# A change to a kernel

A Trainium2 kernel in raw Bass. Each change is traced through the code before it is run; then its result is given, and at the end why.

## The inputs

The reference program's inputs, by name, type and shape:

~~~text
L0_attn_x: float32 [8, 512, 512]
L0_attn_qkv_w: float32 [1536, 512]
L0_attn_qkv_norm_w: float32 [512]
L0_attn_proj_w: float32 [512, 512]
L0_attn_proj_norm_w: float32 [512]
L0_attn_norm_w: float32 [512]
L0_attn_s: float32 [16]
L0_ffn_W1: float32 [2048, 512]
L0_ffn_W2: float32 [512, 2048]
L0_ffn_W3: float32 [2048, 512]
~~~

## The kernel

This version passes the check below. Parts that the changes do not touch are left out, as marked.

~~~python
from contextlib import ExitStack
import numpy as np
import concourse.bass as bass
from concourse import mybir
ALU = mybir.AluOpType
ACT = mybir.ActivationFunctionType
AX = mybir.AxisListType
F32 = mybir.dt.float32
F16 = mybir.dt.float16
I32 = mybir.dt.int32
P = 128
EXPONENT = 0x7F800000
LN_EPS = 1e-5
RMS_EPS = float(np.finfo(np.float32).eps)
OUT_NORM_EPS = 1e-6
TINY = 1e-30
X_SCALE = 2.0 ** 11
W_SCALE = 2.0 ** 15
QKV_SCALE = 2.0 ** 6
SCORE_SCALE = 2.0 ** -20
def macaron_kernel(nc, x, qkv_w, qkv_norm_w, proj_w, proj_norm_w, norm_w, s, w1, w2, w3, out):
    B, T, D = x.shape
    H = w1.shape[0]
    HEADS = s.shape[0]
    HD = D // HEADS
    TT = T // P
    KT = D // P
    HT = H // P
    HG = P // HD
    GROUPS = HEADS // HG
    QKV_T = 3 * D // P
    PROJ_T = D // P
    QK_SCALE = float(HD) ** -0.5
    STAGES = 4
    FOURTHS = 4
    BUTTERFLIES = HT.bit_length() - 1
    assert (D, T, HG, QKV_T, PROJ_T, HT) == (512, 512, 4, 12, 4, 16)
    HID_SCALE = W_SCALE / D
    ctx = ExitStack()
    with ctx:
        def sb(name, shape, dt=F32):
            return ctx.enter_context(nc.sbuf_tensor(name, shape, dt))
        def sem(name):
            return ctx.enter_context(nc.semaphore(name))
# ... lines 45 to 54 left out
        qT = sb("qT", [P, T])
# ... lines 56 to 59 left out
        work = sb("work", [P, max(sum(sizes.values()), early_use)])
# ... lines 61 to 68 left out
        gate, hfull, qdec, flow = at["gate"], at["hfull"], at["qdec"], at["flow"]
        BLOCKS = 3
        qs = at["qs"].bitcast(F16).rearrange("p (h t) -> p h t", h=HG)
        ks = at["ks"].bitcast(F16).rearrange("p (h t) -> p h t", h=HG)
        kdec = at["kdec"].bitcast(F16).rearrange("p (a e) -> p a e", a=2)
        sc = at["sc"].bitcast(F16).rearrange("p (b a h t) -> p b a h t", b=2, a=2, h=HG)
        q_parts = sc[:, 0].rearrange("p a h t -> p a (h t)")
        k_parts = sc[:, 1].rearrange("p a h t -> p a (h t)")
        def values(buffer):
            return buffer.rearrange("p t d -> p (t d)").bitcast(F16).rearrange("p (t g a e) -> p t g a e", t=TT, g=GROUPS, a=2)
        state = at["state"].rearrange("p (c e) -> p c e", c=TT - 1)
# ... lines 80 to 128 left out
        def bank(name):
            return ctx.enter_context(nc.psum_tensor(name, [P, 512], F32))
# ... lines 131 to 145 left out
        q_hi, q_lo, q_dec = sem("q_hi"), sem("q_lo"), sem("q_dec")
        q_moved, k_moved = sem("q_moved"), sem("k_moved")
        k_hi, k_lo, kd_hi, kd_lo = sem("k_hi"), sem("k_lo"), sem("kd_hi"), sem("kd_lo")
# ... lines 149 to 165 left out
        def feed_forward(which, slots):
            steps = []
            for j in range(HT):
                steps += [("gate", j)] + slots.get(3 * j, []) + [("lin", j)] + slots.get(3 * j + 1, [])
                if j:
                    steps += [("down", j - 1)]
                steps += [("low", j)] + slots.get(3 * j + 2, [])
            return steps + [("down", HT - 1)] + slots.get(3 * HT, []) + [("resid", (which, t)) for t in range(TT)]
        def norm_steps(which):
            pre = [("stat", which)] + [("prep", (which, t)) for t in range(3)]
            tr0 = [("turn", (which, 0)), ("prep", (which, 3)), ("turn", (which, 1))]
            tr1 = [("turn", (which, 2)), ("turn", (which, 3))]
            return pre, tr0, tr1
        def add(slots, at, steps):
            slots.setdefault(at, []).extend(steps)
        def attention_slots(at):
            slots = {}
            pre, tr0, tr1 = norm_steps("qkv")
            add(slots, at, tr0)
            add(slots, at + 1, tr1)
            for t in range(TT):
                add(slots, at + 3 + t // 2, [("v", t)])
            at += 7
            for g in range(GROUPS):
                b = at + (3 + TT) * g
                add(slots, b - 3, [("q", g)])
                add(slots, b - 2, [("qlow", g), ("k", g)])
                add(slots, b - 1, [("klow", g), ("kturn", g)])
                add(slots, b, [("score", (g, 0)), ("kv", g)])
                add(slots, b + 1, [("score", (g, 1)), ("state", g)])
                for c in range(TT):
                    add(slots, b + 2 + c, [("pv", (g, c))] + ([("score", (g, c + 2))] if c < TT - 2 else []))
            at += (3 + TT) * (GROUPS - 1) + 1 + TT
            pre, tr0, tr1 = norm_steps("o")
            add(slots, at + 1, [("ostat", 0), ("ostat", 1)])
            add(slots, at + 3, [("ostat", 2), ("ostat", 3)])
            add(slots, at + 5, pre)
            add(slots, at + 7, tr0)
            add(slots, at + 8, tr1)
            add(slots, at + 9, [("proj", 0), ("proj", 1)])
            add(slots, at + 10, [("proj", 2), ("proj", 3)])
            pre, tr0, tr1 = norm_steps("ffn2")
            add(slots, at + 11, pre)
            add(slots, at + 13, tr0)
            add(slots, at + 14, tr1)
            assert at + 14 <= 3 * HT
            return slots
        def second_slots():
            slots = {}
            pre, tr0, tr1 = norm_steps("ffn1")
            add(slots, 10, pre)
            add(slots, 14, tr0)
            add(slots, 15, tr1)
            add(slots, 40, norm_steps("qkv")[0])
            return slots
        def last_attention_slots():
            slots = attention_slots(1)
            return {**slots, 0: norm_steps("qkv")[0]}
        def first_steps():
            pre, tr0, tr1 = norm_steps("ffn1")
            steps = [("wsum", 0), ("wsum", 1), pre[0], ("wscale", 0)] + pre[1:] + tr0
            steps += tr1 + [("wprep", 0), ("wprep", 1)]
            steps += [("wturn", 0), ("wprep", 2), ("wturn", 1), ("wprep", 3), ("wsum", 2), ("wsum", 3), ("wscale", 1)]
            flies = [(t, st) for t in range(KT) for st in range(BUTTERFLIES)]
            n_pre, n_tr0, n_tr1 = norm_steps("next")
            for j in range(HT):
                steps += [("gate", j)]
# ... lines 233 to 239 left out
                if j < HT - 1:
                    steps += [("wturn", 2 * j + 3)]
                if j < HT - 2:
                    steps += [("wprep", 2 * j + 5)]
                if j < HT - 4 and j % 2:
                    steps += [("wscale", (j + 3) // 2)]
                if 0 < j <= 2 * KT:
                    steps += [("w2sum", j - 1)]
                steps += [("fly", f) for f in flies[2 * j:2 * j + 2]]
                if j >= 3 and j % 3 == 0 and j <= 3 * FOURTHS:
                    steps += [("qsum", j // 3 - 1)]
                if j == HT - 3:
                    steps += [("wtop", 0), ("qmean", 0)]
                steps += [("low", j)]
            for j in range(HT + 1):
                if j < HT:
                    steps += [("w2turn", j)]
                if j:
                    steps += [("w2had", j - 1)]
            slots = {0: n_pre, 2: n_tr0, 3: n_tr1, 4: [("decay", 0)], 5: [("qscale", 0)], 6: [("qprep", 0), ("qscale", 1)]}
            for r in range(8):
                slots[7 + r] = [("qturn", r)]
                if r < 6:
                    slots[7 + r] = [("qscale", r + 2)] + slots[7 + r]
                if r < 7:
                    slots[7 + r] += [("qprep", r + 1)]
            for j in range(HT):
                steps += [("down", j)] + slots.get(j, [])
            return steps + [("resid", ("ffn1", t)) for t in range(TT)]
        FIRST = first_steps()
        WITH_ATTENTION = feed_forward("ffn1", attention_slots(0))
        SECOND = feed_forward("ffn2", second_slots())
        SECOND_WITH_ATTENTION = feed_forward("ffn2", last_attention_slots())
        LAST = feed_forward("ffn2", {})
        NORM = norm_steps("qkv")[0]
        def bank_use(step, arg):
            if step == "turn":
                return arg[1] % 2, 2
            if step == "v":
# ... lines 279 to 288 left out
        def count_uses(steps):
            fills, copies, uses, before = [0, 0], [0, 0], {}, {}
            for step, arg in steps:
                before[step, arg] = tuple(copies)
                use = bank_use(step, arg)
                if use:
                    uses[step, arg] = (use[0], fills[use[0]])
                    fills[use[0]] += 1
                    copies[use[0]] += use[1]
                elif step == "pv":
                    uses[step, arg] = uses["pv", (arg[0], 0)]
            return uses, before, tuple(fills), tuple(copies)
        USES = {id(x): count_uses(x) for x in (FIRST, WITH_ATTENTION, SECOND, SECOND_WITH_ATTENTION, LAST, NORM)}
        class Place:
            def __init__(self, steps, fills, copies, ffn=0, attn=0, norm=None, stats=None, block=0, loaded=0, x2=x2, y=yt, x=None):
                self.steps, self.ffn, self.attn, self.norm, self.stats = steps, ffn, attn, norm or {}, stats or {}
                self.uses, self.before, self.all_fills, self.all_copies = USES[id(steps)]
                self.fills, self.copies, self.x2, self.y = fills, copies, x2, y
                self.x, self.block, self.loaded = x, block, loaded
                self.which = "ffn1" if steps is FIRST or steps is WITH_ATTENTION else "ffn2"
            def filled(self, step, arg):
                b, n = self.uses[step, arg]
                return b, self.fills[b] + (n + 1)
            def copied(self, step, arg, b):
                return self.copies[b] + self.before[step, arg][b]
            def after(self):
                return ([a + n for a, n in zip(self.fills, self.all_fills)],
                        [a + n for a, n in zip(self.copies, self.all_copies)])
        def known_zero(v):
            return isinstance(v, int) and v <= 0
# ... lines 319 to 327 left out
            def first_of(i):
                before = i - 1
                m, m_ln = before * 4 + 2, before * 3 + 2
                a = Place(WITH_ATTENTION, [fills[b] + before * per_fill[b] for b in range(2)],
                          [copies[b] + before * per_copy[b] for b in range(2)], ffn=2 * i - 1, attn=before,
                          norm={"qkv": m, "o": m + 1, "ffn2": m + 2}, stats={"qkv": m_ln, "ffn2": m_ln + 1},
                          block=i, loaded=i)
                run(a)
                return a.after(), m + 2, m_ln + 1
# ... lines 337 to 346 left out
        def attention_buffers(place):
            return place.x or (place.x2, place.y)
        def norm_source(place, which):
            return {"ffn1": xin, "next": x_next, "qkv": x1}.get(which) or attention_buffers(place)[0]
        def norm_target(place, which):
            return xt if which in ("ffn1", "next") else attention_buffers(place)[1]
        def hidden(place, j):
            return first_hid[j] if place.steps is FIRST else hid[:, j % 2]
        block = ctx.enter_context(nc.Block())
        @block.sync
        def _(sp):
            def load_chunk(j):
                for m, mat in enumerate((w1, w3)):
                    sp.dma_start(stage[:, j % STAGES, m, :], mat[P * j:P * (j + 1), :]).then_inc(w_loaded[j % STAGES], 16)
            def load_quarter(q, dst, done):
                src = qkv_w[q * D:(q + 1) * D, :] if q < 3 else proj_w
                sp.dma_start(dst, src.rearrange("(c p) d -> p c d", p=P)).then_inc(done, 16)
            def load_w2(t):
                sp.dma_start(w2n[:, t, :], w2[P * t:P * (t + 1), :]).then_inc(w2_loaded[t], 16)
# ... lines 366 to 369 left out
            for j in range(STAGES, HT):
# ... lines 371 to 376 left out
                if j == 10:
                    sp.dma_start(x_next, x[1].rearrange("(t p) d -> p t d", p=P)).then_inc(x_next_loaded, 16)
                    for dst, src in ((qnw_row, qkv_norm_w), (nw_row, norm_w), (pw_row, proj_norm_w), (s_row, s)):
                        sp.dma_start(dst[:], src.rearrange("(a n) -> a n", a=1).partition_broadcast(P)).then_inc(rows_loaded, 16)
                if j >= 9 and j % 3 == 0:
                    q = j // 3 - 2
# ... lines 383 to 408 left out
            def link(ins):
                chain[0] += 1
                ins.then_inc(pool_chain, 1)
                pool.wait_ge(pool_chain, chain[0])
# ... lines 413 to 466 left out
                        nc.gpsimd.iota(tiny[:, 0:1], [[0, 1]], base=P, channel_multiplier=-1,
                                       allow_small_or_imprecise_dtypes=True).then_inc(decay_numbers, 1)
                        pool.wait_ge(decay_exp, 1)
                        nc.gpsimd.affine_select(out=mask[:], in_=mask[:], pattern=[[0, HEADS], [1, P]], compare_op=ALU.is_ge,
                                                fill=0.0, base=0, channel_multiplier=-1).then_inc(decay_exp, 1)
            program(pool, run)
        @block.scalar
        def _(act):
            act.wait_ge(pool_const, 1)
            nc.scalar.copy(ident16[:], ident[:]).then_inc(act_const, 1)
            act.wait_ge(dve_const, 1)
            squares = [(act_const, 1)]
            def sum_squares(v, out, done):
                act.wait_ge(*squares[-1])
                nc.scalar.activation(junk[:], v, ACT.Square, accum_out=out).then_inc(done, 1)
                squares.append((done, 1 + sum(1 for d, _ in squares if d is done)))
            def run(place):
                n = place.ffn
                for step, arg in place.steps:
                    if step == "wsum":
                        j = arg
                        act.wait_ge(w_loaded[j % STAGES], 32 * (j // STAGES + 1))
                        for m in range(2):
                            sum_squares(stage[:, j % STAGES, m, :], row_ss[:, j, m:m + 1], w_ss)
                    elif step == "w2sum":
# ... lines 492 to 501 left out
                    elif step == "w2turn":
# ... lines 503 to 507 left out
                        else:
                            act.wait_ge((hfull_ready, lo_ready)[j], HT)
                        nc.scalar.copy(w2c[j % 2], a_bank[b][:]).then_inc(a_free[b], 1)
                    elif step == "w2had":
                        j = arg
# ... lines 513 to 526 left out
                    elif step == "qscale":
                        act.wait_ge(q_scales, 1)
                        for r in (2 * arg, 2 * arg + 1):
                            act.wait_ge(wst_loaded[r // 4], 16)
                            part = 6 if r < QKV_T else 7
                            nc.scalar.activation(wst[:, r, :], wst[:, r, :], ACT.Copy, scale=tiny[:, part:part + 1]).then_inc(q_scaled, 1)
                    elif step == "gate":
                        j = arg
# ... lines 535 to 540 left out
                    elif step == "lin":
# ... lines 542 to 547 left out
                        elif j != 1 and not known_zero(n * (HT - 1) + max(j - 1, 0)):
                            act.wait_ge(d_step, n * (HT - 1) + max(j - 1, 0))
                        nc.scalar.copy(hidden(place, j)[:, 0, :], hfull).then_inc(hi_ready, 1)
                    elif step == "turn":
                        which, t = arg
# ... lines 553 to 555 left out
                                       a_bank[b][:].rearrange("p (k t) -> p k t", k=KT)).then_inc(a_free[b], 1)
                    elif step == "qturn":
                        b, fill = place.filled(step, arg)
                        act.wait_ge(a_ready[b], fill)
                        dst, r = (wqkv, 2 * arg) if 2 * arg < QKV_T else (wproj, 2 * arg - QKV_T)
                        nc.scalar.copy(dst[:, :, P * r:P * (r + 2)].rearrange("p k (a t) -> p a k t", a=2),
                                       a_bank16[b]).then_inc(a_free[b], 1)
                    elif step == "q":
                        b, fill = place.filled(step, arg)
                        act.wait_ge(a_ready[b], fill)
                        ag = place.attn * GROUPS + arg
                        if not known_zero(ag):
                            act.wait_ge(q_lo, ag)
                            act.wait_ge(q_dec, ag)
                        nc.scalar.mul(qT[:], a_bank[b][:], QKV_SCALE / X_SCALE).then_inc(a_free[b], 1)
                        act.wait_ge(a_free[b], place.copied(step, arg, b) + 1)
                        nc.scalar.copy(q_parts[:, 0, :], qT[:]).then_inc(q_hi, 1)
                    elif step == "k":
                        b, fill = place.filled(step, arg)
                        ag = place.attn * GROUPS + arg
                        act.wait_ge(a_ready[b], fill)
                        if not known_zero(ag):
                            act.wait_ge(sc_lo, TT * ag)
                        nc.scalar.mul(flow, a_bank[b][:], QKV_SCALE / X_SCALE).then_inc(a_free[b], 1)
                        act.wait_ge(a_free[b], place.copied(step, arg, b) + 1)
                        nc.scalar.copy(k_parts[:, 0, :], flow).then_inc(k_hi, 1)
                    elif step == "v":
                        t = arg
                        b, fill = place.filled(step, arg)
                        act.wait_ge(a_ready[b], fill)
                        if t == 0 and not known_zero(place.attn) and place.x is None:
                            act.wait_ge(y_stored, 16 * place.attn)
                        nc.scalar.mul(values(attention_buffers(place)[0])[:, t, :, 0, :],
                                      a_bank[b][:].rearrange("p (g e) -> p g e", g=GROUPS), QKV_SCALE / X_SCALE).then_inc(a_free[b], 1)
                    elif step == "kturn":
                        b, _ = place.filled(step, arg)
                        act.wait_ge(a_free[b], place.copied(step, arg, b) + 1)
                        nc.scalar.copy(kdec[:, 0, :], flow[:, 0:(TT - 1) * P]).then_inc(kd_hi, 1)
                    elif step == "score":
                        g, c = arg
                        b, _ = place.filled(step, arg)
                        act.wait_ge(a_free[b], place.copied(step, arg, b) + 1)
                        nc.scalar.copy(sc[:, c % 2, 0], flow.rearrange("p (h t) -> p h t", h=HG)).then_inc(sc_hi, 1)
                    elif step == "pv" and arg[1] == TT - 1:
                        g = arg[0]
# ... lines 601 to 606 left out
        @block.vector
        def _(dve):
            chain = [0]
            def link(ins):
                chain[0] += 1
                ins.then_inc(dve_chain, 1)
                dve.wait_ge(dve_chain, chain[0])
            def power(out, in_, flip):
                if flip:
                    return nc.vector.tensor_scalar(out.bitcast(I32), in_.bitcast(I32), EXPONENT, EXPONENT,
                                                   ALU.bitwise_and, ALU.bitwise_xor)
                return nc.vector.tensor_scalar(out.bitcast(I32), in_.bitcast(I32), EXPONENT, None, ALU.bitwise_and)
            def move(parts, dst, blocks, part):
                for i in blocks:
                    for h in range(HG):
                        ins = nc.vector.tensor_copy(dst[HD * i:HD * (i + 1), h, :], parts[HD * h:HD * (h + 1), part, :])
                return ins
            def inverse_norm(out, ss):
                link(nc.vector.tensor_scalar(out.bitcast(I32), ss.bitcast(I32), 24, None, ALU.logical_shift_right))
                return nc.vector.tensor_scalar(out.bitcast(I32), out.bitcast(I32), -float(1 << 23), float(189 << 23),
                                               ALU.mult, ALU.add)
            dve.wait_ge(pool_const, 4)
            ip, ij = junk[:, 2 * P:3 * P].bitcast(I32), junk[:, 3 * P:4 * P].bitcast(I32)
            link(nc.vector.tensor_tensor(ip, ip, ij, ALU.bitwise_and))
            for shift in (4, 2, 1):
                link(nc.vector.tensor_scalar(ij, ip, shift, None, ALU.logical_shift_right))
                link(nc.vector.tensor_tensor(ip, ip, ij, ALU.bitwise_xor))
            link(nc.vector.tensor_scalar(ip, ip, 1, None, ALU.bitwise_and))
# ... lines 635 to 640 left out
            def run(place):
                n, a = place.ffn, place.attn
                for step, arg in place.steps:
# ... lines 644 to 658 left out
                    elif step == "wturn":
                        j, m = divmod(arg, 2)
                        b, fill = place.filled(step, arg)
                        dst = (w1t, w3t)[m][:, :, :, P * j:P * (j + 1)]
                        dve.wait_ge(a_ready[b], fill)
                        dve.wait_ge(a_free[b], place.copied(step, arg, b) + 1)
                        nc.vector.tensor_tensor(dst[:, 1], a_bank[b][:].rearrange("p (k h) -> p k h", k=KT), dst[:, 0],
                                                ALU.subtract).then_inc(a_free[b], 1)
                    elif step == "wtop":
                        dve.wait_ge(w_sc, HT // 2)
                        link(nc.vector.tensor_tensor(f2[:], rows[:, 1, :, 0], rows[:, 1, :, 1], ALU.mult))
                        nc.vector.tensor_reduce(tops[:, 0:1], f2[:], AX.X, ALU.max)
                        dve.wait_ge(w2_ss, 4 * KT)
                        link(nc.vector.tensor_reduce(tiny[:, 11:11 + KT], ss2[:], AX.X, ALU.add))
                        nc.vector.tensor_reduce(tops[:, 1:2], tiny[:, 11:11 + KT], AX.X, ALU.max).then_inc(w2_tops, 1)
                        dve.wait_ge(w2_all, 1)
                        link(inverse_norm(tiny[:, 5:6], top_all[:, 1:2]))
                        link(power(tiny[:, 4:5], top_all[:, 0:1], True))
                        link(nc.vector.tensor_tensor(tiny[:, 5:6], tiny[:, 5:6], tiny[:, 4:5], ALU.mult))
                        link(nc.vector.tensor_scalar(tiny[:, 5:6], tiny[:, 5:6], 2.0 * HID_SCALE / 2.0 ** 6 * W_SCALE, None, ALU.mult))
                        nc.vector.tensor_scalar(f2[:], f2[:], tiny[:, 5:6], 0.25 / HID_SCALE, ALU.mult, ALU.mult).then_inc(w2_f, 1)
                        link(nc.vector.reciprocal(ffn_unscale[:], tiny[:, 5:6]))
                        link(nc.vector.tensor_scalar(ffn_unscale[:], ffn_unscale[:], 0.5 / float(np.sqrt(H)), None, ALU.mult))
                    elif step == "w2had":
                        j = arg
                        dve.wait_ge(w2_hi, j + 1)
                        nc.vector.scalar_tensor_tensor(out=w2t[:, 1, j, :], in0=had_bank[j % 2][:], scalar=f2[:, j:j + 1],
                                                       in1=w2t[:, 0, j, :], op0=ALU.mult, op1=ALU.subtract).then_inc(w2_lo, 1)
                    elif step == "decay":
# ... lines 688 to 694 left out
                        nc.vector.tensor_reduce(decay_bound[:], s_row[:], AX.X, ALU.max).then_inc(decay_fit, 1)
                        dve.wait_ge(decay_fit, 1)
                        nc.vector.tensor_scalar(decay_bound[:], decay_bound[:], 0.0, None, ALU.max)
                        dve.wait_ge(decay_numbers, 3)
                        nc.vector.tensor_scalar(junk[:, 0:P], junk[:, 0:P], 0.0, None, ALU.max).then_inc(decay_rates, 1)
                        for i, row in ((1, qnw_row), (2, pw_row)):
                            link(nc.vector.tensor_reduce(tiny[:, i:i + 1], row[:], AX.X, ALU.max, apply_absolute_value=True))
                            link(nc.vector.tensor_scalar(tiny[:, i:i + 1], tiny[:, i:i + 1], TINY, None, ALU.max))
                            link(power(tiny[:, i:i + 1], tiny[:, i:i + 1], True))
                            link(nc.vector.tensor_scalar(tiny[:, i:i + 1], tiny[:, i:i + 1], 0.25, None, ALU.mult))
                            link(nc.vector.tensor_scalar(row[:], row[:], tiny[:, i:i + 1], None, ALU.mult))
                            link(nc.vector.reciprocal(tiny[:, 8 + i:9 + i], tiny[:, i:i + 1]))
                        dve.wait_ge(decay_top, 1)
                        link(power(decay_bound[:], decay_bound[:], True))
                        link(nc.vector.tensor_scalar(decay_bound[:], decay_bound[:], 0.25, None, ALU.mult))
                        dve.wait_ge(act_const, 2)
                        nc.vector.tensor_scalar(lam_rev[:], lam_rev[:], decay_bound[:], None, ALU.mult)
                        dve.wait_ge(decay_exp, 2)
                        nc.vector.tensor_scalar(mask[:], mask[:], decay_bound[:], None, ALU.mult).then_inc(decay_fit, 1)
                        dve.wait_ge(q_scales, 1)
                        nc.vector.tensor_scalar(proj_scale[:], tiny[:, 4:5], tiny[:, 10:11], 1.0 / X_SCALE, ALU.mult, ALU.mult)
                        link(nc.vector.tensor_scalar(tiny[:, 8:9], tiny[:, 3:4], tiny[:, 9:10], None, ALU.mult))
                        link(nc.vector.reciprocal(o_scale[:], decay_bound[:]))
                        link(nc.vector.tensor_scalar(o_scale[:], o_scale[:], QK_SCALE / (QKV_SCALE ** 3 * SCORE_SCALE), None, ALU.mult))
                        link(nc.vector.tensor_scalar(o_scale[:], o_scale[:], tiny[:, 8:9], tiny[:, 8:9], ALU.mult, ALU.mult))
# ... lines 720 to 738 left out
                    elif step == "low":
                        j = arg
                        dve.wait_ge(hi_ready, n * HT + (j + 1))
                        parts = hidden(place, j)
                        nc.vector.tensor_tensor(parts[:, 1, :], hfull, parts[:, 0, :], ALU.subtract).then_inc(lo_ready, 1)
                    elif step == "resid":
                        which, t = arg
# ... lines 746 to 749 left out
                        nc.vector.scalar_tensor_tensor(out=dst[:, t, :], in0=d_bank[t][:], scalar=ffn_unscale[:],
                                                       in1=src[:, t, :], op0=ALU.mult, op1=ALU.add).then_inc(res_done, 1)
                    elif step == "stat" and arg != "o":
                        m, m_ln = place.norm[arg], place.stats[arg]
# ... lines 754 to 763 left out
                        for t in range(TT):
                            nc.vector.bn_stats(stat[:, t, :], src[:, t, :]).then_inc(ln_stats, 1)
                        dve.wait_ge(ln_stats, TT * (m_ln + 1))
                        even, odd = stat[:, 0:TT, 1], stat[:, 0:TT, 4]
# ... lines 768 to 783 left out
                    elif step == "ostat":
                        t = arg
                        src = attention_buffers(place)[0]
                        dve.wait_ge(a_free[1], place.copied(step, arg, 1))
                        nc.vector.bn_stats(stat[:, t, :], src[:, t, :]).then_inc(o_stats, 1)
                        nc.vector.tensor_tensor(src[:, t, :], src[:, t, :], nw_row[:], ALU.mult).then_inc(o_scaled, 1)
                        dve.wait_ge(o_scaled, TT * a + (t + 1))
                        nc.vector.bn_stats(stat[:, TT + t, :], src[:, t, :]).then_inc(o_stats, 1)
                    elif step == "stat":
                        m = place.norm[arg]
# ... lines 794 to 839 left out
                    elif step == "qsum":
                        dve.wait_ge(qst_loaded, 16 * (arg + 1))
                        nc.vector.tensor_reduce(asum[:, 4 * arg:4 * arg + 4], qst, AX.X, ALU.add,
                                                apply_absolute_value=True).then_inc(q_sum, 1)
                    elif step == "qmean":
                        dve.wait_ge(q_all, 1)
                        nc.vector.tensor_reduce(tiny[:, 3:4], asum_all[:, 0:QKV_T], AX.X, ALU.add)
                        link(nc.vector.tensor_reduce(tiny[:, 4:5], asum_all[:, QKV_T:QKV_T + PROJ_T], AX.X, ALU.add))
                        nc.vector.tensor_scalar(tiny[:, 3:4], tiny[:, 3:4], 1.0 / (3 * D * D), 1e-5, ALU.mult, ALU.max)
                        link(nc.vector.tensor_scalar(tiny[:, 4:5], tiny[:, 4:5], 1.0 / (D * D), 1e-5, ALU.mult, ALU.max))
                        nc.vector.reciprocal(tiny[:, 6:8], tiny[:, 3:5]).then_inc(q_scales, 1)
                    elif step == "qlow":
                        ag = a * GROUPS + arg
                        dve.wait_ge(q_hi, ag + 1)
                        nc.vector.tensor_tensor(q_parts[:, 1, :], qT[:], q_parts[:, 0, :], ALU.subtract).then_inc(q_lo, 1)
                        move(q_parts, qs, (0, 2), 0)
                        dve.wait_ge(q_lo, ag + 1)
                        move(q_parts, qs, (1,), 1).then_inc(q_moved, 1)
                    elif step == "klow":
                        ag = a * GROUPS + arg
                        dve.wait_ge(k_hi, ag + 1)
                        nc.vector.tensor_tensor(k_parts[:, 1, :], flow, k_parts[:, 0, :], ALU.subtract).then_inc(k_lo, 1)
                        move(k_parts, ks, (0, 1), 0)
                        dve.wait_ge(k_lo, ag + 1)
                        move(k_parts, ks, (2,), 1).then_inc(k_moved, 1)
                    elif step == "v":
                        t = arg
                        b, fill = place.filled(step, arg)
                        dve.wait_ge(a_ready[b], fill)
                        dve.wait_ge(a_free[b], place.copied(step, arg, b) + 1)
                        v = values(attention_buffers(place)[0])[:, t]
                        nc.vector.scalar_tensor_tensor(out=v[:, :, 1, :], in0=a_bank[b][:].rearrange("p (g e) -> p g e", g=GROUPS),
                                                       scalar=QKV_SCALE / X_SCALE, in1=v[:, :, 0, :], op0=ALU.mult,
                                                       op1=ALU.subtract).then_inc(a_free[b], 1)
                    elif step == "kturn":
                        g = arg
                        ag = a * GROUPS + g
                        b, fill = place.filled(step, arg)
                        dve.wait_ge(a_ready[b], fill)
                        dve.wait_ge(k_lo, ag + 1)
                        dec = lam_rev[:, HG * g:HG * (g + 1)]
                        for c in range(TT - 1):
# ... lines 882 to 885 left out
                        ins.then_inc(a_free[b], 1)
                        dve.wait_ge(kd_hi, ag + 1)
                        nc.vector.tensor_tensor(kdec[:, 1, :], flow[:, 0:(TT - 1) * P], kdec[:, 0, :], ALU.subtract).then_inc(kd_lo, 1)
                    elif step == "score":
                        g, c = arg
# ... lines 891 to 895 left out
                        else:
                            dve.wait_ge(kd_lo, a * GROUPS + (g + 1))
                        masked = flow.rearrange("p (h t) -> p h t", h=HG)
                        nc.vector.scalar_tensor_tensor(out=masked, in0=a_bank[b][:].rearrange("p (h t) -> p h t", h=HG),
# ... lines 900 to 910 left out
                    elif step == "state":
                        g = arg
                        ag = a * GROUPS + g
                        b, _ = place.filled("kv", g)
                        dve.wait_ge(a_free[b], place.copied("kv", g, b) + 1)
                        for c in range(1, TT - 1):
                            if c > 1:
                                dve.wait_ge(state_done, (TT - 2) * ag + (c - 1))
                            nc.vector.scalar_tensor_tensor(out=state[:, c, :], in0=state[:, c - 1, :], scalar=lam_T[:, g:g + 1],
                                                           in1=state[:, c, :], op0=ALU.mult, op1=ALU.add).then_inc(state_done, 1)
                    elif step == "proj":
                        t = arg
# ... lines 923 to 929 left out
        def _(pe):
            pe.wait_ge(pool_const, 1)
            pe.wait_ge(act_const, 1)
            def take(place, step, arg):
                b, _ = place.uses[step, arg]
                free = place.copied(step, arg, b)
                if not known_zero(free):
                    pe.wait_ge(a_free[b], free)
                return b
            def landed(place, step, arg, b):
                free = place.copied(step, arg, b)
                if not known_zero(free):
                    pe.wait_ge(a_free[b], free)
            def run(place):
                n = place.ffn
                for step, arg in place.steps:
                    if step == "wturn":
                        b = take(place, step, arg)
                        pe.wait_ge(w_norm, arg + 1)
                        for k in range(KT):
                            ins = nc.tensor.transpose(a_bank[b][:, P * k:P * (k + 1)], cent[:, arg % 2, P * k:P * (k + 1)], ident[:])
                        ins.then_inc(a_ready[b], 1)
                    elif step == "w2turn":
                        j = arg
                        b = take(place, step, arg)
                        pe.wait_ge(w2_but, KT)
                        for t in range(KT):
                            ins = nc.tensor.transpose(a_bank[b][:, P * t:P * (t + 1)], w2n[:, t, P * j:P * (j + 1)], ident[:])
                        ins.then_inc(a_ready[b], 1)
                    elif step == "w2had":
                        j = arg
                        b, _ = place.uses["w2turn", j]
                        pe.wait_ge(a_free[b], place.copied("w2turn", j, b) + 1)
                        pe.wait_ge(dve_const, 2)
                        if j >= 2:
                            pe.wait_ge(w2_lo, j - 1)
                        else:
                            pe.wait_ge((gate_ready, hfull_ready)[j], HT)
                        nc.tensor.matmul(had_bank[j % 2][:], hadamard[:], w2c[j % 2], start=True, stop=True).then_inc(w2_had, 1)
                    elif step in ("gate", "lin"):
# ... lines 970 to 975 left out
                        if place.steps is FIRST:
                            tile = 2 * j + (step == "lin")
                            pe.wait_ge(a_free[tile % 2], place.copied("wturn", tile, tile % 2) + 2)
                        if not known_zero(n * HT + j):
                            pe.wait_ge(gate_ready if step == "gate" else hfull_ready, n * HT + j)
                        for k in range(KT):
                            for wp, xp in ((0, 0), (0, 1), (1, 0)):
# ... lines 983 to 985 left out
                    elif step == "down":
                        j = arg
                        parts = hidden(place, j)
                        pe.wait_ge(lo_ready, n * HT + (j + 1))
                        if place.steps is FIRST:
                            pe.wait_ge(w2_lo, j + 1)
                        if j == 0 and not known_zero(n):
                            pe.wait_ge(res_done, n * TT)
                        for t in range(TT):
                            for hp, wp in ((0, 0), (0, 1), (1, 0)):
# ... lines 996 to 1001 left out
                    elif step == "turn":
                        which, t = arg
                        m = place.norm[which]
                        b = take(place, step, arg)
                        pe.wait_ge(ln_norm, TT * m + (t + 1))
                        for k in range(KT):
                            ins = nc.tensor.transpose(a_bank[b][:, P * k:P * (k + 1)], cent[:, t % 3, P * k:P * (k + 1)], ident[:])
                        ins.then_inc(a_ready[b], 1)
                    elif step == "qturn":
                        b = take(place, step, arg)
                        pe.wait_ge(q_tern, 2 * (arg + 1))
                        for r in range(2):
                            for k in range(KT):
# ... lines 1015 to 1028 left out
                    elif step in ("q", "k"):
# ... lines 1030 to 1033 left out
                        for k in range(KT):
                            for part in range(2):
                                ins = nc.tensor.matmul(a_bank[b][:], wqkv[:, k, col:col + P], src[:, part, k, :],
                                                       start=(k == 0 and part == 0), stop=(k == KT - 1 and part == 1))
                        ins.then_inc(a_ready[b], 1)
                    elif step == "kturn":
                        b = take(place, step, arg)
                        pe.wait_ge(a_free[0], place.copied("k", arg, 0) + 1)
                        for c in range(TT - 1):
                            ins = nc.tensor.transpose(a_bank[b][:, P * c:P * (c + 1)], flow[:, P * c:P * (c + 1)], ident[:])
                        ins.then_inc(a_ready[b], 1)
                    elif step == "score":
                        g, c = arg
                        b = take(place, step, arg)
                        if c == 0:
                            pe.wait_ge(q_moved, place.attn * GROUPS + (g + 1))
                            pe.wait_ge(k_moved, place.attn * GROUPS + (g + 1))
                        for h in range(HG):
                            ins = nc.tensor.matmul(a_bank[b][:, P * h:P * (h + 1)], ks[0:BLOCKS * HD, h, P * c:P * (c + 1)],
                                                   qs[0:BLOCKS * HD, h, P * c:P * (c + 1)], start=True, stop=True)
                        ins.then_inc(a_ready[b], 1)
                    elif step == "kv":
                        g = arg
                        b = take(place, step, arg)
                        pe.wait_ge(kd_lo, place.attn * GROUPS + (g + 1))
                        if g == 0:
                            pe.wait_ge(a_free[1 - b], place.copied("v", TT - 2, 1 - b) + 2)
                        v = values(attention_buffers(place)[0])
                        for c in range(TT - 1):
# ... lines 1063 to 1066 left out
                    elif step == "pv":
                        g, c = arg
                        b = place.uses[step, arg][0]
                        if c == 0:
                            take(place, step, arg)
                        pe.wait_ge(sc_lo, TT * (place.attn * GROUPS + g) + (c + 1))
                        if c:
                            if c == 1:
                                pe.wait_ge(q_dec, place.attn * GROUPS + (g + 1))
                            if c >= 2:
                                pe.wait_ge(state_done, (TT - 2) * (place.attn * GROUPS + g) + (c - 1))
                            nc.tensor.matmul(a_bank[b][:, P * c:P * (c + 1)], qdec[:, P * c:P * (c + 1)], state[:, c - 1, :],
                                             start=False, stop=False, skip_group_check=True)
# ... lines 1080 to 1101 left out
_INS = ["L0_attn_x", "L0_attn_qkv_w", "L0_attn_qkv_norm_w", "L0_attn_proj_w", "L0_attn_proj_norm_w", "L0_attn_norm_w",
        "L0_attn_s", "L0_ffn_W1", "L0_ffn_W2", "L0_ffn_W3"]
def kernel(**inputs):
# ... lines 1105 to 1110 left out
    for name in _INS:
        a = _np.ascontiguousarray(inputs[name])
        arrays[f"in_{name}_dram"] = a
        args.append(nc.dram_tensor(f"in_{name}_dram", a.shape, _mybir.dt.from_np(a.dtype), kind="ExternalInput").ap())
    args.append(nc.dram_tensor("out_0_dram", inputs["L0_attn_x"].shape, _mybir.dt.float32, kind="ExternalOutput").ap())
# ... lines 1116 to 1118 left out
~~~

## The check

Each version is built for the chip and then run in the instruction-level simulator with its race detector on. The run must end, and the outputs must be finite and agree with the reference within bounds. A version can fail by a data race, a semaphore race, a deadlock, NaN or inf, wrong values, a read of memory that it has not written, or a refusal by the build. The simulator fills memory that was never written with NaN and refuses most reads of bytes that still belong to an earlier tile. The race detector takes semaphore waits and drains, with what follows from them, as order. Queue order serves between TensorE's matmuls and transposes, except in the row-tile case below; on another engine it does not order a compute instruction's write after an earlier compute instruction's read, whatever the distance. It also counts as data races, when nothing orders them, two engines on one PSUM bank and 32-partition quadrant, reads included; two matmuls from different row tiles of one tiling mode into one bank and quadrant; and two Pool instructions in which different Q7 cores both read or both write the same 16 partitions, the cores being counted from each operand's start partition. A wait on an engine's compute instruction covers its earlier compute instructions. Most reads of SBUF or PSUM bytes last written under another tensor's name are refused, padding included.

## Change 1, to the kernel above

~~~diff
--- before.py
+++ after.py
@@ -191,8 +191,8 @@
                 add(slots, b - 3, [("q", g)])
                 add(slots, b - 2, [("qlow", g), ("k", g)])
                 add(slots, b - 1, [("klow", g), ("kturn", g)])
-                add(slots, b, [("score", (g, 0)), ("kv", g)])
-                add(slots, b + 1, [("score", (g, 1)), ("state", g)])
+                add(slots, b, [("score", (g, 0))])
+                add(slots, b + 1, [("kv", g), ("score", (g, 1)), ("state", g)])
                 for c in range(TT):
                     add(slots, b + 2 + c, [("pv", (g, c))] + ([("score", (g, c + 2))] if c < TT - 2 else []))
             at += (3 + TT) * (GROUPS - 1) + 1 + TT
@@ -216,7 +216,11 @@
             add(slots, 10, pre)
             add(slots, 14, tr0)
             add(slots, 15, tr1)
-            add(slots, 40, norm_steps("qkv")[0])
+            pre = norm_steps("qkv")[0]
+            add(slots, 35, pre[:1])
+            add(slots, 38, pre[1:2])
+            add(slots, 41, pre[2:3])
+            add(slots, 44, pre[3:])
             return slots
         def last_attention_slots():
             slots = attention_slots(1)
@@ -249,20 +253,24 @@
                 if j >= 3 and j % 3 == 0 and j <= 3 * FOURTHS:
                     steps += [("qsum", j // 3 - 1)]
                 if j == HT - 3:
-                    steps += [("wtop", 0), ("qmean", 0)]
+                    steps += [("wtop", 0)]
+                if j == HT - 1:
+                    steps += [("wfit", 0), ("qmean", 0)]
                 steps += [("low", j)]
             for j in range(HT + 1):
                 if j < HT:
                     steps += [("w2turn", j)]
                 if j:
                     steps += [("w2had", j - 1)]
-            slots = {0: n_pre, 2: n_tr0, 3: n_tr1, 4: [("decay", 0)], 5: [("qscale", 0)], 6: [("qprep", 0), ("qscale", 1)]}
+            slots = {0: n_pre, 2: n_tr0, 3: n_tr1, 4: [("decay", 0)], 5: [("qscale", 0)],
+                     6: [("qprep", 0), ("qscale", 1)]}
             for r in range(8):
                 slots[7 + r] = [("qturn", r)]
                 if r < 6:
                     slots[7 + r] = [("qscale", r + 2)] + slots[7 + r]
                 if r < 7:
                     slots[7 + r] += [("qprep", r + 1)]
+            add(slots, 10, [("fit", 0)])
             for j in range(HT):
                 steps += [("down", j)] + slots.get(j, [])
             return steps + [("resid", ("ffn1", t)) for t in range(TT)]
@@ -476,6 +484,10 @@
             nc.scalar.copy(ident16[:], ident[:]).then_inc(act_const, 1)
             act.wait_ge(dve_const, 1)
             squares = [(act_const, 1)]
+            def move_high(parts, dst):
+                for h in range(HG):
+                    ins = nc.scalar.copy(dst[0:HD, h, :], parts[HD * h:HD * (h + 1), 0, :])
+                return ins
             def sum_squares(v, out, done):
                 act.wait_ge(*squares[-1])
                 nc.scalar.activation(junk[:], v, ACT.Square, accum_out=out).then_inc(done, 1)
@@ -570,6 +582,8 @@
                         nc.scalar.mul(qT[:], a_bank[b][:], QKV_SCALE / X_SCALE).then_inc(a_free[b], 1)
                         act.wait_ge(a_free[b], place.copied(step, arg, b) + 1)
                         nc.scalar.copy(q_parts[:, 0, :], qT[:]).then_inc(q_hi, 1)
+                        act.wait_ge(q_hi, ag + 1)
+                        move_high(q_parts, qs).then_inc(q_moved, 1)
                     elif step == "k":
                         b, fill = place.filled(step, arg)
                         ag = place.attn * GROUPS + arg
@@ -579,6 +593,8 @@
                         nc.scalar.mul(flow, a_bank[b][:], QKV_SCALE / X_SCALE).then_inc(a_free[b], 1)
                         act.wait_ge(a_free[b], place.copied(step, arg, b) + 1)
                         nc.scalar.copy(k_parts[:, 0, :], flow).then_inc(k_hi, 1)
+                        act.wait_ge(k_hi, ag + 1)
+                        move_high(k_parts, ks).then_inc(k_moved, 1)
                     elif step == "v":
                         t = arg
                         b, fill = place.filled(step, arg)
@@ -616,10 +632,9 @@
                     return nc.vector.tensor_scalar(out.bitcast(I32), in_.bitcast(I32), EXPONENT, EXPONENT,
                                                    ALU.bitwise_and, ALU.bitwise_xor)
                 return nc.vector.tensor_scalar(out.bitcast(I32), in_.bitcast(I32), EXPONENT, None, ALU.bitwise_and)
-            def move(parts, dst, blocks, part):
-                for i in blocks:
-                    for h in range(HG):
-                        ins = nc.vector.tensor_copy(dst[HD * i:HD * (i + 1), h, :], parts[HD * h:HD * (h + 1), part, :])
+            def move(parts, dst, i, part):
+                for h in range(HG):
+                    ins = nc.vector.tensor_copy(dst[HD * i:HD * (i + 1), h, :], parts[HD * h:HD * (h + 1), part, :])
                 return ins
             def inverse_norm(out, ss):
                 link(nc.vector.tensor_scalar(out.bitcast(I32), ss.bitcast(I32), 24, None, ALU.logical_shift_right))
@@ -671,6 +686,7 @@
                         dve.wait_ge(w2_ss, 4 * KT)
                         link(nc.vector.tensor_reduce(tiny[:, 11:11 + KT], ss2[:], AX.X, ALU.add))
                         nc.vector.tensor_reduce(tops[:, 1:2], tiny[:, 11:11 + KT], AX.X, ALU.max).then_inc(w2_tops, 1)
+                    elif step == "wfit":
                         dve.wait_ge(w2_all, 1)
                         link(inverse_norm(tiny[:, 5:6], top_all[:, 1:2]))
                         link(power(tiny[:, 4:5], top_all[:, 0:1], True))
@@ -704,6 +720,7 @@
                             link(nc.vector.tensor_scalar(tiny[:, i:i + 1], tiny[:, i:i + 1], 0.25, None, ALU.mult))
                             link(nc.vector.tensor_scalar(row[:], row[:], tiny[:, i:i + 1], None, ALU.mult))
                             link(nc.vector.reciprocal(tiny[:, 8 + i:9 + i], tiny[:, i:i + 1]))
+                    elif step == "fit":
                         dve.wait_ge(decay_top, 1)
                         link(power(decay_bound[:], decay_bound[:], True))
                         link(nc.vector.tensor_scalar(decay_bound[:], decay_bound[:], 0.25, None, ALU.mult))
@@ -852,16 +869,16 @@
                         ag = a * GROUPS + arg
                         dve.wait_ge(q_hi, ag + 1)
                         nc.vector.tensor_tensor(q_parts[:, 1, :], qT[:], q_parts[:, 0, :], ALU.subtract).then_inc(q_lo, 1)
-                        move(q_parts, qs, (0, 2), 0)
+                        move(q_parts, qs, 2, 0)
                         dve.wait_ge(q_lo, ag + 1)
-                        move(q_parts, qs, (1,), 1).then_inc(q_moved, 1)
+                        move(q_parts, qs, 1, 1).then_inc(q_moved, 1)
                     elif step == "klow":
                         ag = a * GROUPS + arg
                         dve.wait_ge(k_hi, ag + 1)
                         nc.vector.tensor_tensor(k_parts[:, 1, :], flow, k_parts[:, 0, :], ALU.subtract).then_inc(k_lo, 1)
-                        move(k_parts, ks, (0, 1), 0)
+                        move(k_parts, ks, 1, 0)
                         dve.wait_ge(k_lo, ag + 1)
-                        move(k_parts, ks, (2,), 1).then_inc(k_moved, 1)
+                        move(k_parts, ks, 2, 1).then_inc(k_moved, 1)
                     elif step == "v":
                         t = arg
                         b, fill = place.filled(step, arg)
@@ -1046,8 +1063,8 @@
                         g, c = arg
                         b = take(place, step, arg)
                         if c == 0:
-                            pe.wait_ge(q_moved, place.attn * GROUPS + (g + 1))
-                            pe.wait_ge(k_moved, place.attn * GROUPS + (g + 1))
+                            pe.wait_ge(q_moved, 2 * (place.attn * GROUPS + (g + 1)))
+                            pe.wait_ge(k_moved, 2 * (place.attn * GROUPS + (g + 1)))
                         for h in range(HG):
                             ins = nc.tensor.matmul(a_bank[b][:, P * h:P * (h + 1)], ks[0:BLOCKS * HD, h, P * c:P * (c + 1)],
                                                    qs[0:BLOCKS * HD, h, P * c:P * (c + 1)], start=True, stop=True)
~~~

### Trace

1. The diff, hunk by hunk.
- `attention_slots`: `("kv", g)` goes from slot b, after score (g,0), to slot b+1, ahead of score (g,1). Touches PSUM bank counts, `kdec`, `state`.
- `second_slots`: the qkv `stat` and three `prep` steps go from slot 40 to slots 35, 38, 41, 44.
- `first_steps`: `wtop` stays at j = 13; new `wfit`, with `qmean`, goes to j = 15. New `fit` joins down slot 10; the other slots line is only rewrapped.
- ACT gains `move_high`, called in `q` and `k`. It writes partitions 0:32 of `qs` and `ks` and increments `q_moved`, `k_moved`.
- DVE `move` takes one block. `wfit` and `fit` become branches. `qlow` and `klow` drop block 0.
- PE's score waits double.

2. Coverage of `qs` and `ks`. HD = 512/16 = 32, HG = 4. Before: `qs` blocks 0 and 2 hold the high part, block 1 the low. Now ACT writes `dst[0:HD, h, :]` from `parts[HD*h:HD*(h+1), 0, :]` (block 0 high), and DVE does `move(q_parts, qs, 2, 0)` and `move(q_parts, qs, 1, 1)`. `ks`: ACT block 0 high, DVE block 1 high and block 2 low, as before. PE reads `0:BLOCKS * HD` = 0:96, all written. The new copies are fp16, SBUF to SBUF, starting at partitions 0, 32, 64, 96; ScalarE reads and writes SBUF, and the start bytes are unmoved for each partition.

3. Does ACT read `q_parts[:, 0, :]` before its own copy has landed? The copy increments `q_hi`, and `act.wait_ge(q_hi, ag + 1)` precedes `move_high`. `k_hi` does the same, and `ag` is set in both branches. Only that copy increments each semaphore in the printed lines, so the values are ag+1 after group ag. Closed.

4. Counts. Per group, ACT adds 1 to `q_moved` (last of four copies) and DVE adds 1 (last copy of block 1). First group: PE waits 2. Group 1: 4. Group 3 of the first attention: 8. Each increment follows its engine's earlier copies, which the wait covers.

5. Could 2(ag+1) be met by ACT's increment for the next group in place of DVE's for this one? Group g+1 has b' = b+7, so ACT's `q` is in slot b+4. In slot b+3 ACT ran score (g,3): `act.wait_ge(a_free[b], place.copied(step, arg, b) + 1)`, met by DVE's masked multiply. DVE issued that after `qlow` and `klow` of group g, and it depends on the PE score matmuls, which follow PE's wait. So both group-g increments and the PE wait itself precede ACT's next one. In the other direction, DVE's `qlow` g+1 waits `q_hi` for g+1, behind ACT's move of group g. The same holds for `k` (slot b+5, `k_hi`). No increment can stand in for another.

6. Does ACT overwrite `qs[0:32]` or `ks[0:32]` while PE still reads them? The last read of group g is score (g,3). The chain in step 5 (PE matmul, DVE evacuation, ACT wait on `a_free`) orders it before ACT's new write. ACT's earlier write to those bytes precedes the PE read through `q_moved`, so write after write is ordered too.

7. The new ACT reads of `q_parts[:, 0]` and `k_parts[:, 0]` are followed by ACT writes to the same bytes: score (g,0) writes `sc[:, 0, 0]`, score (g,1) writes `sc[:, 1, 0]`. Queue order on ACT does not serve for write after read. But PE score (g,0) waits for both `q_moved` and `k_moved` at 2(ag+1), which include ACT's copies; DVE's multiply follows PE, and ACT waits on that before its `sc` write. Ordered by semaphores.

8. First group: `qs` lies in `work`, which had early uses. Before, DVE wrote block 0. ACT's `q` waits `a_ready`. PE got there after the qkv turns, which wait `ln_norm` from DVE preps issued after FIRST's DVE work. ACT's own earlier work and Pool's reach DVE through the weights that DVE consumed. The aliasing offsets are left out; the printed chain reaches the engines that used the area.

9. `kv` moved. `bank_use` is partly left out; the printed wait on `a_free[1 - b]` for v 2 (bank 0 if v alternates as turn does) puts kv in bank 1, while `ostat` waits on `a_free[1]`, so pv is there too. `count_uses` recomputes fills and copies from the new order for every engine. PE: score (g,0), kv, score (g,1), state has no PE work, pv (g,0). kv waits `kd_lo` of kturn in slot b-1, already issued. DVE and ACT follow the same list, so no circular wait appears.

10. Is `state[:, 0]` landed when pv (g,1) reads it with no `state_done` wait? `take` at pv (g,0) waits for bank 1's copies, kv's included. Does the next kturn overwrite `kdec` too soon? ACT's write waits DVE's evacuation of PE kturn g+1, after kv g in PE order. DVE `state` waits `copied("kv", ...) + 1` and still follows kv. Closed.

11. `second_slots`: 3·HT = 48, so slots 35, 38, 41, 44 are emitted. ffn1's turns end in slot 15; no other norm falls between. Is the norm's scratch safe across feed-forward steps? Elsewhere `pre` sits at +11 and prep 3 at +13, with feed-forward steps between, so prep's inputs already survive `low` and gate work. The m and m_ln counts do not depend on slot.

12. `wfit`: DVE increments `w2_tops` at j = 13 and waits `w2_all` at j = 15. Between them DVE has no fly (16 flies end at j = 7), no qsum (last at j = 12), no wscale (last at j = 11). Nothing printed touches `top_all`, `f2` or `tiny[:, 5:6]`. `tiny[:, 4:5]` is still written by `wfit` before `qmean`. The printed uses of `f2` (w2had) and of `q_scales` (qscale) come after the j loop. Some ACT and Pool waits are left out.

13. `fit` at down slot 10: `add` appends after qscale 5, qturn 3, qprep 4. The removed neighbours include waits: `decay_top`, `act_const` 2, `decay_exp` 2 and `q_scales` 1 no longer stand before qprep 0 to 4. Could qprep overtake ACT's decay work? ACT's qscale follows decay in the step list, and its `q_scaled` is the natural gate, though qprep's body is left out. Pool's last decay lines are iota, a wait on `decay_exp` 1 and `affine_select`; none awaits the later `decay_fit`. `mask`, `lam_rev`, `o_scale` serve attention, after FIRST. `tiny[:, 9:11]` is completed by linked reciprocals in decay. Closed on printed lines.

14. Weighing. No fault is certain on any schedule. The riskiest new access is ACT's write to `qs[0:32]` against PE's previous scores; ACT's `a_free` wait in score (g,3) orders it, and the same wait keeps the shared `q_moved` count unambiguous. Residual doubt lies in hidden qprep and Pool lines. The forecast is a pass.

Verdict before the run: it passes the check (chance of passing: 83 in 100).

### Result

The version passed the check.

## Why change 1 passed

A near version failed with a data race:

~~~text
RaceCondition: Single-core race (core 0)
WRITE(work) without proper synchronization with prior op READ(work) which is Activation instruction #221, but this WRITE is only synchronized with Activation instructions through #220.
Prior Instruction I-939 : ACT TensorCopy out=[dt.float16@work_set+18432:[[26624, 32], [1, 512]]] in=[dt.float32@work_set+11136:[[13312, 32], [1, 512]]] 
Current Instruction I-2914 : DVE TensorTensor wait:S[k_lo]>=R[DVE_tmp_2886] out=[dt.float32@work_set+11136:[[13312, 128], [1, 128]]] in=[dt.float32@a_bank1_set:[[512, 128], [1, 128]], dt.float32@lam_rev_set:[[16, 128], [1, 4], [0, 32]]] op=AluOpType.mult 
~~~

From that version to this one (the hunks that bear on the fault; 2 others are left out):

~~~diff
--- before.py
+++ after.py
@@ -485,7 +485,7 @@
             act.wait_ge(dve_const, 1)
             squares = [(act_const, 1)]
-            def move_high(src, dst):
+            def move_high(parts, dst):
                 for h in range(HG):
-                    ins = nc.scalar.copy(dst[0:HD, h, :], src[HD * h:HD * (h + 1), :])
+                    ins = nc.scalar.copy(dst[0:HD, h, :], parts[HD * h:HD * (h + 1), 0, :])
                 return ins
             def sum_squares(v, out, done):
@@ -578,10 +578,11 @@
                         ag = place.attn * GROUPS + arg
                         if not known_zero(ag):
-                            act.wait_ge(q_moved, 2 * ag)
+                            act.wait_ge(q_lo, ag)
                             act.wait_ge(q_dec, ag)
                         nc.scalar.mul(qT[:], a_bank[b][:], QKV_SCALE / X_SCALE).then_inc(a_free[b], 1)
                         act.wait_ge(a_free[b], place.copied(step, arg, b) + 1)
                         nc.scalar.copy(q_parts[:, 0, :], qT[:]).then_inc(q_hi, 1)
-                        move_high(qT, qs).then_inc(q_moved, 1)
+                        act.wait_ge(q_hi, ag + 1)
+                        move_high(q_parts, qs).then_inc(q_moved, 1)
                     elif step == "k":
                         b, fill = place.filled(step, arg)
@@ -589,10 +590,10 @@
                         act.wait_ge(a_ready[b], fill)
                         if not known_zero(ag):
-                            act.wait_ge(k_moved, 2 * ag)
                             act.wait_ge(sc_lo, TT * ag)
                         nc.scalar.mul(flow, a_bank[b][:], QKV_SCALE / X_SCALE).then_inc(a_free[b], 1)
                         act.wait_ge(a_free[b], place.copied(step, arg, b) + 1)
                         nc.scalar.copy(k_parts[:, 0, :], flow).then_inc(k_hi, 1)
-                        move_high(flow, ks).then_inc(k_moved, 1)
+                        act.wait_ge(k_hi, ag + 1)
+                        move_high(k_parts, ks).then_inc(k_moved, 1)
                     elif step == "v":
                         t = arg
~~~

The easiest place to break was the source of ACT's new copies. In the passing version `move_high(k_parts, ks)` reads `parts[HD * h:HD * (h + 1), 0, :]`, the fp16 high part, after `act.wait_ge(k_hi, ag + 1)`. The near version ran `move_high(flow, ks)`, so ACT read the fp32 `flow` itself after the `k_hi` copy.

DVE's kturn then overwrites `flow` with the product of the bank and `lam_rev`, having waited `k_lo`. That wait follows klow's subtract, which follows `k_hi`; it therefore covers ACT only up to the copy that increments `k_hi`. The message says this: the write is synchronized with ACT through #220, and the unordered read is #221, I-939, 32 partitions of fp32 into fp16, the shape of one `move_high` copy. That #220 is the `k_hi` copy is likely.

In the passing version no ACT read of `flow` follows the `k_hi` copy until the kdec copy, so `k_lo` covers kturn. The moved read falls on `k_parts[:, 0, :]`, next written by ACT's own score copies; those wait for DVE's evacuation of score matmuls, which wait for `k_moved` at 2(ag+1), ACT's increment included. The deciding rule is the check's: a semaphore wait orders a write after an earlier read only through the instruction that it covers.

On a chip. No chip run of this version is shown, and a pass in the simulator leaves that open.

The trace in hindsight. The forecast was right. Step 7 decided it: it follows the new reads of `q_parts[:, 0]` and `k_parts[:, 0]` to the next writes, and the `q_moved`/`k_moved` chain holds. Step 3 shows the other half, the wait on the high copy, but the trace never says that `flow` is left unread by the move, which is what the near version broke. Recounted: 0:96 partitions, 2 increments per group, 8 after group 3, 16 flies ending at j = 7, last wscale at j = 11; all hold. Steps 8, 9, 12 and 13 rested partly on left-out lines (`work` offsets, `bank_use`, the qprep body, Pool); the pass settles those doubts for the simulator only.

To carry over. When a copy moves to another engine, check which buffer it reads and whether the wait before that buffer's next overwrite covers the new read itself, not just an earlier instruction on the same engine.
